# A change to a kernel

A Trainium2 kernel in Tile for eight cores. Each change is traced through the code before it is run; then its result is given, and at the end why.

## The inputs

From the reference program:

~~~python
kernel_name = 'mk_perceiver_d1_seqx_r8_1e314c'
~~~

The reference program's inputs, by name, type and shape, before any split over the cores:

~~~text
x: bfloat16 [1, 128, 512]
ctx_4096: bfloat16 [1, 2048, 512]
L0_xattn_Wq: bfloat16 [512, 512]
L0_xattn_Wk: bfloat16 [512, 128]
L0_xattn_Wv: bfloat16 [512, 128]
L0_xattn_Wo: bfloat16 [512, 512]
L0_attn_in_proj_w: bfloat16 [18560, 512]
L0_attn_conv_w: bfloat16 [10240, 1, 4]
L0_attn_conv_b: bfloat16 [10240]
L0_attn_dt_bias: bfloat16 [128]
L0_attn_D: bfloat16 [128]
L0_attn_norm_w: bfloat16 [8192]
L0_attn_out_proj_w: bfloat16 [512, 8192]
L0_ffn_W_gate: bfloat16 [512, 8]
L0_ffn_b_gate: bfloat16 [8]
L0_ffn_W_e: bfloat16 [8, 512, 512]
L0_ffn_b_e: bfloat16 [8, 512]
~~~

## The kernel

This version passes the check below.

~~~python
import concourse.bass as bass
from concourse import mybir
DT = mybir.dt
BF = DT.bfloat16
F32 = DT.float32
A = mybir.ActivationFunctionType
ALU = mybir.AluOpType
X = mybir.AxisListType.X
C8 = ("core_a", "core_b", "hbm")
G = [list(range(8))]
SAFE = 75.0
def input_shard_spec():
    return {
        "ctx_4096": (None, C8, None),
        "L0_xattn_Wq": (None, C8),
        "L0_attn_dt_bias": (C8,),
        "L0_attn_D": (C8,),
        "L0_attn_norm_w": (C8,),
        "L0_attn_out_proj_w": (None, C8),
        "L0_ffn_W_e": (None, None, C8),
        "L0_ffn_b_e": (None, C8),
    }
def kernel(tc, ins, outs):
    with tc.sbuf_pool(name="sb", bufs=1) as sb, tc.psum_pool(name="ps", bufs=1) as ps:
        with tc.manual_schedule():
            body(tc, ins, outs, sb, ps)
def body(tc, ins, outs, sb, ps):
    nc = tc.nc
    V, S, P, T = nc.vector, nc.scalar, nc.gpsimd, nc.tensor
    out = outs[0]
    def after(inst, on, why):
        tc.add_manual_dep(
            inst.ins,
            on.ins.name,
            mybir.DependencyInfo(mybir.DependencyClass.Sync, mybir.DependencyReason.DATA),
            reason=why,
        )
    def tile(name, shape, dtype=BF):
        return sb.tile(shape, dtype, name=name)
    def bank(b, name, shape, dtype=F32):
        return ps.tile(list(shape), dtype, name=name, offset=b * 2048)
    mbank = bank(7, "mbank", [128, 512])
    jp = mbank[:, 384:512]
    def pm(shape):
        n = 1
        for d in shape[1:]:
            n *= d
        v = mbank[0 : shape[0], 0:n]
        return v if len(shape) == 2 else v.rearrange("p (a b) -> p a b", a=shape[1])
    tcount = [0]
    def pt_(name, shape=(128, 1024), dtype=BF):
        tcount[0] += 1
        return bank(4 + tcount[0] % 2, name, shape, dtype)
    ctx = tile("ctx", [128, 2, 512])
    wk = tile("wk", [128, 4, 128])
    wv = tile("wv", [128, 4, 128])
    xs = tile("x", [128, 512])
    wq = tile("wq", [128, 4, 64])
    wo = tile("wo", [128, 4, 512])
    ctx_rows = ins["ctx_4096"][0].rearrange("(a p) d -> p a d", p=128)
    nc.sync.dma_start(out=ctx[:, 0, :], in_=ctx_rows[:, 0, :])
    nc.scalar.dma_start(out=ctx[:, 1, :], in_=ctx_rows[:, 1, :])
    nc.sync.dma_start(out=xs[:], in_=ins["x"][0])
    nc.scalar.dma_start(out=wk[:], in_=ins["L0_xattn_Wk"].rearrange("(p a) d -> p a d", a=4))
    nc.sync.dma_start(out=wv[:], in_=ins["L0_xattn_Wv"].rearrange("(p a) d -> p a d", a=4))
    nc.sync.dma_start(out=wq[:], in_=ins["L0_xattn_Wq"].rearrange("(p a) d -> p a d", a=4))
    nc.sync.dma_start(out=wo[:], in_=ins["L0_xattn_Wo"].rearrange("(a p) d -> p a d", p=128))
    S.preload_act_table_set("natural_log_exp_and_others")
    pid = nc.sync.partition_id()
    inw = ins["L0_attn_in_proj_w"]
    winx = tile("winx", [128, 8, 512])
    wing = tile("wing", [128, 8, 512])
    winbc = tile("winbc", [128, 2, 512])
    wdt = tile("wdt", [16, 512])
    cwr = tile("cwr", [10, 512])
    cbr = tile("cbr", [128, 1280])
    smr = tile("smr", [1, 32])
    nwr = tile("nwr", [8, 128])
    wop = tile("wop", [128, 4, 1024])
    we = tile("we", [128, 8, 4, 64])
    wg = tile("wg", [128, 4, 8])
    ber = tile("ber", [1, 512])
    bgr = tile("bgr", [1, 8])
    xo = tile("xo", [16, 512])
    x_rows = inw[8192:16384].rearrange("(g i p) d -> g p i d", g=8, i=8)
    g_rows = inw[0:8192].rearrange("(g i p) d -> g p i d", g=8, i=8)
    bc_rows = inw[16384:18432].rearrange("(b g p) d -> g p b d", b=2, g=8)
    dt_rows = inw[18432:18560].rearrange("(g h) d -> g h d", g=8)
    cw_ = ins["L0_attn_conv_w"]
    cb_ = ins["L0_attn_conv_b"]
    opw = ins["L0_attn_out_proj_w"].rearrange("(b p) c -> p b c", p=128)
    def load(dst, src):
        return nc.sync.dma_start(out=dst, in_=src)
    def load_rows(dst, rows, i0, n):
        return load(dst[:, i0 : i0 + n, :], rows[bass.ds(pid, 1), :, i0 : i0 + n, :][0])
    load(cwr[0:8, :], cw_[0:8192].rearrange("(g i p) o k -> g i (p o k)", g=8, i=8)[bass.ds(pid, 1)][0])
    load(cwr[8:10, :], cw_[8192:10240].rearrange("(b g p) o k -> g b (p o k)", b=2, g=8)[bass.ds(pid, 1)][0])
    junk = tile("junk", [128, 512])
    ident = tile("ident", [128, 128])
    identf = tile("identf", [128, 128], F32)
    tri = tile("tri", [128, 128])
    strict = tile("strict", [128, 128])
    onesf = tile("onesf", [128, 128], F32)
    ones = tile("ones", [128, 128])
    halfr = tile("halfr", [128, 128])
    epsc = tile("epsc", [128, 1], F32)
    epsg = tile("epsg", [128, 1], F32)
    vsnd = tile("vsnd", [128, 2, 8, 18])
    ksnd = tile("ksnd", [128, 258])
    blk = tile("blk", [128, 16])
    hid = tile("hid", [128, 128], F32)
    negA = tile("negA", [128, 16], F32)
    xpre = tile("xpre", [128, 10, 131])
    k128 = tile("k128", [128, 8, 258])
    k16 = k128[0:16]
    q128 = tile("q128", [128, 4, 128])
    q128s = tile("q128s", [128, 512])
    q16 = q128[0:16]
    V.memset(ones[:], 1.0)
    V.memset(junk[:], 0.0)
    V.memset(onesf[:], 1.0)
    V.memset(halfr[:], 0.5)
    V.memset(epsc[:], 1e-5)
    V.memset(epsg[:], 4e-5)
    V.memset(vsnd[:, :, :, 16:18], 1.0)
    V.memset(ksnd[:, 257:258], 0.0)
    V.memset(q128[:], 0.0)
    V.memset(q128s[:], 0.0)
    V.memset(k128[:], 0.0)
    P.affine_select(ident[:], ones[:], [[-1, 128]], ALU.is_equal, 0.0, base=0, channel_multiplier=1)
    P.affine_select(tri[:], ones[:], [[1, 128]], ALU.is_ge, 0.0, base=0, channel_multiplier=-1)
    P.affine_select(strict[:], ones[:], [[-1, 128]], ALU.is_gt, 0.0, base=0, channel_multiplier=1)
    P.affine_select(identf[:], onesf[:], [[-1, 128]], ALU.is_equal, 0.0, base=0, channel_multiplier=1)
    P.iota(hid[:], [[-1, 128]], base=-1, channel_multiplier=0, allow_small_or_imprecise_dtypes=True)
    pidp = nc.gpsimd.partition_id()
    pidv = nc.vector.partition_id()
    P.tensor_copy(negA[:], hid[:, bass.ds(pidp * 16, 16)])
    P.memset(xpre[:, :, 0:3], 0.0)
    P.memset(cbr[:], 0.0)
    V.tensor_reduce(blk[:], ident[:].rearrange("p (r i) -> p i r", i=16), axis=X, op=ALU.max)
    def warm(n):
        for _ in range(n):
            T.matmul(jp[:], junk[:, 0:128], junk[:, 0:128], start=True, stop=True)
    warm(16)
    ctxT = tile("ctxT", [128, 4, 256])
    cps = [pt_("ctp"), pt_("ctp")]
    for r in range(2):
        for a in range(4):
            T.transpose(
                cps[a // 2][:, (a % 2) * 256 + r * 128 : (a % 2) * 256 + r * 128 + 128], ctx[:, r, a::4], ident[:]
            )
    S.copy(ctxT[:, 0:2, :].rearrange("p a k -> p (a k)"), cps[0][:, 0:512])
    V.tensor_copy(ctxT[:, 2:4, :].rearrange("p a k -> p (a k)"), cps[1][:, 0:512])
    warm(5)
    st0 = tile("st0", [128, 6], F32)
    mv0 = tile("mv0", [128, 2], F32)
    rs0 = tile("rs0", [128, 1], F32)
    V.bn_stats(st0[:], xs[:])
    V.bn_aggr(mv0[:], st0[:])
    xcb = tile("xcb", [128, 512])
    V.tensor_scalar(xcb[:], xs[:], mv0[:, 0:1], None, op0=ALU.subtract)
    kp = bank(0, "kp", [128, 256])[:]
    vp = bank(2, "vp", [128, 256])[:]
    for a in range(4):
        T.matmul(kp, wk[:, a, :], ctxT[:, a, :], start=a == 0, stop=a == 3)
    for r in range(2):
        for a in range(4):
            T.matmul(
                vp[:, r * 128 : r * 128 + 128],
                ctxT[:, a, r * 128 : r * 128 + 128],
                wv[:, a, :],
                start=a == 0,
                stop=a == 3,
            )
    xp_ = pt_("xnp")
    for a in range(4):
        T.transpose(xp_[:, a * 128 : a * 128 + 128], xcb[:, a::4], ident[:])
    warm(8)
    V.tensor_reduce(ksnd[:, 256:257], kp, axis=X, op=ALU.max, apply_absolute_value=True)
    S.copy(ksnd[:, 0:256], kp)
    gate_in = V.tensor_copy(vsnd[:, :, :, 0:16], vp.rearrange("p (r s d) -> p r s d", r=2, s=8))
    v16 = tile("v16", [128, 8, 2, 18])
    with tc.collective(replica_groups=G, shared_outs=[k16[:], v16[:]], sems=2) as cc:
        cc.remote_dma_broadcast_einops(k16[:], ksnd[:], remote_sem=cc.sems[0], rearrange="R (S p) f -> S p R f")
        cc.remote_dma_broadcast_einops(v16[:], vsnd[:], remote_sem=cc.sems[1], rearrange="R p a S d -> S p R a d")
        kv_trig = cc.last_trigger
        cc.wait_inc(cc.sems[0], 16, acquire=[k16[:]])
        cc.wait_inc(cc.sems[1], 16, acquire=[v16[:]])
    after(load_rows(winx, x_rows, 0, 4), gate_in, "behind the k/v exchange")
    load_rows(winx, x_rows, 4, 4)
    load_rows(winbc, bc_rows, 0, 2)
    load(smr[:, 0:16], ins["L0_attn_dt_bias"][:].unsqueeze(0))
    load(smr[:, 16:32], ins["L0_attn_D"][:].unsqueeze(0))
    load(wdt[:], dt_rows[bass.ds(pid, 1)][0])
    load_rows(wing, g_rows, 0, 4)
    load(nwr[:], ins["L0_attn_norm_w"].rearrange("(i p) -> i p", p=128))
    load(cbr[0:1, 0:1024], cb_[0:8192].rearrange("(g c) -> g c", g=8)[bass.ds(pid, 1)])
    load(
        cbr[0:1, 1024:1280].rearrange("o (b c) -> o b c", b=2),
        cb_[8192:10240].rearrange("(b g c) -> g b c", b=2, g=8)[bass.ds(pid, 1)],
    )
    load_rows(wing, g_rows, 4, 4)
    load(xo[:], ins["x"][0].rearrange("(r p) d -> r p d", p=16)[bass.ds(pid, 1)][0])
    load(wop[:, 0:2, :], opw[:, 0:2, :])
    load(wop[:, 2:4, :], opw[:, 2:4, :])
    xcT = tile("xcT", [128, 4, 128])
    S.copy(xcT[:].rearrange("p a k -> p (a k)"), xp_[:, 0:512])
    S.activation(rs0[:], mv0[:, 1:2], A.Ln, bias=epsc[:])
    S.activation(rs0[:], rs0[:], A.Exp, scale=-0.5)
    cwp = pt_("cwp", (128, 4, 10))
    for j in range(4):
        T.transpose(cwp[:, j, :], cwr[:, j::4], ident[0:10, 0:10])
    qp = bank(1, "qp", [128, 64])
    for a in range(4):
        T.matmul(qp[:], xcT[:, a, :], wq[:, a, :], start=a == 0, stop=a == 3)
    qtok = tile("qtok", [128, 64])
    cw = tile("cw", [128, 4, 10], F32)
    V.tensor_scalar(cw[:], cwp[:], 0.5, None, op0=ALU.mult)
    V.tensor_scalar(qtok[:], qp[:], rs0[:, 0:1], 0.25, op0=ALU.mult, op1=ALU.mult)
    warm(5)
    qtp = [bank(3 - i, "qtp", [16, 512], BF) for i in range(2)]
    for i in range(2):
        for r in range(4):
            T.transpose(qtp[i][:, r * 128 : r * 128 + 128], qtok[:, r * 16 : r * 16 + 16], ident[:])
    warm(5)
    mq = tile("mq", [16, 1], F32)
    V.tensor_reduce(mq[:], qtp[1][:], axis=X, op=ALU.max, apply_absolute_value=True)
    wom = tile("wom", [128, 4], F32)
    wjk = tile("wjk", [128, 512])
    for a in range(4):
        if a == 1:
            S.copy(q16[:].rearrange("p r q -> p (r q)"), qtp[0][:])
        S.activation(wjk[:], wo[:, a, :], A.Copy, scale=-1.0 / 512, accum_out=wom[:, a : a + 1])
    q128f = q128[:].rearrange("p r q -> p (r q)")
    q16f = q16[:].rearrange("p r q -> p (r q)")
    mk = tile("mk", [16, 1], F32)
    V.tensor_reduce(mk[:], k16[:, :, 256], axis=X, op=ALU.max)
    bp = pm([128, 1])
    safe = tile("safe", [128, 1], F32)
    flag = tile("flag", [1, 1], DT.int32)
    wxT = tile("wxT", [128, 8, 4, 128])
    wgT = tile("wgT", [128, 8, 4, 128])
    wbcT = tile("wbcT", [128, 2, 4, 128])
    wdtT = tile("wdtT", [128, 4, 16])
    woT = tile("woT", [128, 8, 512])
    woc = tile("woc", [128, 4, 512])
    nw = tile("nw", [128, 8], F32)
    smb = tile("smb", [128, 32], F32)
    diagw = tile("diagw", [128, 10, 4, 128])
    def tr_rows(src, dst, i0, later=False):
        tp = pt_("wtp")
        for i in range(2):
            for a in range(4):
                o = (i * 4 + a) * 128
                T.transpose(tp[:, o : o + 128], src[:, i0 + i, a * 128 : a * 128 + 128], ident[:])
        def evac():
            V.tensor_copy(dst[:, i0 : i0 + 2].rearrange("p i a c -> p (i a c)"), tp[:])
        if later:
            return evac
        evac()
    def tr_small():
        tdt = pt_("tdt", (128, 64))
        for a in range(4):
            T.transpose(tdt[:, a * 16 : a * 16 + 16], wdt[:, a * 128 : a * 128 + 128], ident[0:16, 0:16])
        V.tensor_copy(wdtT[:].rearrange("p a h -> p (a h)"), tdt[:])
        smp = pm([128, 32])
        T.matmul(smp, ones[0:1, :], smr[:], start=True, stop=True)
        V.tensor_copy(smb[:], smp)
    def tr_nw():
        nwp = pt_("nwp", (128, 8))
        T.transpose(nwp[:], nwr[:], ident[0:8, 0:8])
        V.tensor_copy(nw[:], nwp[:])
    def tr_wop(ci0, eng):
        tp = pt_("otp", (128, 2, 512))
        for i in range(2):
            for b in range(4):
                T.transpose(
                    tp[:, i, b * 128 : b * 128 + 128],
                    wop[:, b, (ci0 + i) * 128 : (ci0 + i) * 128 + 128],
                    ident[:],
                )
        for i in range(2):
            if eng[i] == "V":
                V.tensor_scalar(woT[:, ci0 + i, :], tp[:, i, :], nw[:, ci0 + i : ci0 + i + 1], None, op0=ALU.mult)
            else:
                S.activation(woT[:, ci0 + i, :], tp[:, i, :], A.Copy, scale=nw[:, ci0 + i : ci0 + i + 1])
    def diag(i):
        P.tensor_tensor(
            diagw[:, i],
            ident[:].unsqueeze(1).to_broadcast([128, 4, 128]),
            cw[:, :, i : i + 1].to_broadcast([128, 4, 128]),
            op=ALU.mult,
        )
    def woc_v(a):
        V.tensor_scalar(woc[:, a, :], wo[:, a, :], wom[:, a : a + 1], None, op0=ALU.add)
    for i in (8, 9, 0, 1, 2, 3, 4, 5, 6, 7):
        diag(i)
    o_ps = bank(6, "o_ps", [128, 4, 17])
    pts = {}
    def scores(j, kk, qq):
        sp = bank((j % 2) * 2, "sp", [128, 2, 512])
        for a in range(2):
            T.matmul(sp[:, a, :], kk[:, j, a * 128 : a * 128 + 128], qq, start=True, stop=True)
        return sp
    def expo(j, sp, scale):
        pt = sb.tile([128, 2, 512], BF, name="pt", tag="pt", bufs=3)
        S.activation(
            pt[:].rearrange("p a q -> p (a q)"), sp[:].rearrange("p a q -> p (a q)"), A.Exp, scale=scale
        )
        return pt
    def pv(j, pt):
        for a in range(2):
            for r in range(4):
                T.matmul(
                    o_ps[:, r, :],
                    pt[:, a, r * 128 : r * 128 + 128],
                    v16[:, j, a, 0:17],
                    start=(j == 0 and a == 0 and r == 0),
                    stop=(j == 7 and a == 1),
                    skip_group_check=True,
                )
    def prep(j):
        if j == 0:
            V.tensor_scalar(q128s[0:16, :], q16f, safe[0:16, 0:1], None, op0=ALU.mult)
            V.tensor_scalar(flag[:], bp[0:1, :], SAFE, None, op0=ALU.is_gt)
            tr_rows(winx, wxT, 0)
        elif j == 1:
            tr_rows(winx, wxT, 2)
        elif j == 2:
            tr_rows(winx, wxT, 4)
        elif j == 3:
            tr_rows(winx, wxT, 6)
            woc_v(0)
        elif j == 4:
            tr_rows(winbc, wbcT, 0)
            woc_v(1)
        elif j == 5:
            tr_rows(wing, wgT, 0)
            woc_v(2)
        elif j == 6:
            tr_rows(wing, wgT, 2)
            tr_small()
            tr_nw()
            woc_v(3)
    sp = scores(0, k128, q128f)
    warm(4)
    T.matmul(bp, mq[:].to_broadcast([16, 128]), mk[:], start=True, stop=True)
    V.tensor_scalar(safe[:], bp, SAFE, None, op0=ALU.is_le)
    for j in range(8):
        pt = expo(j, sp, safe[:, 0:1] if j < 2 else 1.0)
        if j < 7:
            sp = scores(j + 1, k128, q128f if j + 1 < 2 else q128s[:])
        prep(j)
        pv(j, pt)
        if j == 3:
            rv = nc.values_load(flag[0:1, 0:1], min_val=0, max_val=1)
    with tc.If(rv > 0):
        k17 = tile("k17", [17, 8, 256])
        q17 = tile("q17", [17, 512])
        nm = tile("nm", [128, 4, 17])
        mx = tile("mx", [128, 2], F32)
        V.memset(k17[:], 1.0)
        V.tensor_copy(k17[0:16], k16[:, :, 0:256])
        V.memset(q17[:], 0.0)
        V.tensor_copy(q17[0:16, :], q16f)
        V.memset(nm[:], 0.0)
        for r in range(4):
            for hf in range(2):
                sp = bank(hf * 2, "sp", [128, 2, 512])
                for i in range(2):
                    jj = hf * 4 + i * 2
                    T.matmul(
                        sp[:, i, :].rearrange("p (a k) -> p a k", a=2),
                        q16[:, r, :],
                        k16[:, jj : jj + 2, 0:256],
                        start=True,
                        stop=True,
                    )
                V.tensor_reduce(mx[:, hf : hf + 1], sp[:].rearrange("p a q -> p (a q)"), axis=X, op=ALU.max)
            V.tensor_scalar(nm[:, r, 16:17], mx[:, 0:1], mx[:, 1:2], -1.0, op0=ALU.max, op1=ALU.mult)
            qm = pm([17, 128])
            T.matmul(qm, nm[:, r, :], ident[:], start=True, stop=True)
            V.tensor_tensor(
                q17[:, r * 128 : r * 128 + 128], q17[:, r * 128 : r * 128 + 128], qm, op=ALU.add
            )
        for j in range(8):
            sp = scores(j, k17, q17[:])
            pv(j, expo(j, sp, 1.0))
    attn_snd = tile("attn_snd", [128, 64])
    rl = tile("rl", [128, 4], F32)
    V.reciprocal(rl[:], o_ps[:, :, 16])
    V.tensor_tensor(
        attn_snd[:].rearrange("p (r d) -> p r d", r=4),
        o_ps[:, :, 0:16],
        rl[:].unsqueeze(2).to_broadcast([128, 4, 16]),
        op=ALU.mult,
    )
    attnG = tile("attnG", [128, 8, 64])
    with tc.collective(replica_groups=G, shared_outs=[attnG[:]], sems=1) as cc:
        cc.remote_dma_broadcast_einops(attnG[:], attn_snd[:], remote_sem=cc.sems[0], repeat="R p f -> S p R f")
        ag_trig = cc.last_trigger
        cc.wait_inc(cc.sems[0], 16, acquire=[attnG[:]])
    after(
        load(we[:], ins["L0_ffn_W_e"].rearrange("e (p a) c -> p e a c", a=4)), ag_trig, "behind the attention gather"
    )
    load(wg[:], ins["L0_ffn_W_gate"].rearrange("(p a) e -> p a e", a=4))
    load(ber[:].rearrange("o (e c) -> o e c", e=8), ins["L0_ffn_b_e"][:].unsqueeze(0))
    load(bgr[:], ins["L0_ffn_b_gate"][:].unsqueeze(0))
    x1cp = [bank(hf, "x1cp", [128, 2, 128]) for hf in range(2)]
    for c in range(4):
        T.matmul(
            x1cp[c // 2][:, c % 2, :],
            xcb[:, c * 128 : c * 128 + 128],
            ident[:],
            start=c % 2 == 0,
            stop=False,
            skip_group_check=True,
        )
    tr_rows(wing, wgT, 4)
    tr_wop(0, "SS")
    evac_g = tr_rows(wing, wgT, 6, later=True)
    warm(2)
    attnT = tile("attnT", [128, 4, 128])
    aflat = attnG[:].rearrange("p r d -> p (r d)")
    for h in range(2):
        atp = bank(2 + h, "atp", [128, 2, 128], BF)
        for i in range(2):
            a = h * 2 + i
            T.transpose(atp[:, i, :], aflat[:, a * 128 : a * 128 + 128], ident[:])
        if h == 0:
            S.copy(attnT[:, 0:2, :], atp[:])
        else:
            V.tensor_copy(attnT[:, 2:4, :], atp[:])
    x1cT = tile("x1cT", [128, 4, 128])
    sqx = tile("sqx", [128, 4, 128])
    for dch in range(4):
        for a in range(4):
            T.matmul(
                x1cp[dch // 2][:, dch % 2, :],
                woc[:, a, dch * 128 : dch * 128 + 128],
                attnT[:, a, :],
                start=False,
                stop=a == 3,
                skip_group_check=True,
            )
    for hf in range(2):
        V.tensor_copy(x1cT[:, hf * 2 : hf * 2 + 2, :], x1cp[hf][:])
        S.activation(sqx[:, hf * 2 : hf * 2 + 2, :], x1cp[hf][:], A.Square)
    evac_g()
    vB = bank(6, "vB", [128, 129])
    bcp = bank(2, "bcp", [128, 272])
    xpp = [bank(3 + hf, "xpp", [128, 4, 128]) for hf in range(2)]
    def wcol(w, i, c):
        return w[:, i, c, :]
    def x_pe(i0, i1):
        for i in range(i0, i1):
            for a in range(4):
                T.matmul(xpp[i // 4][:, i % 4, :], wcol(wxT, i, a), x1cT[:, a, :], start=a == 0, stop=a == 3)
    for i in range(2):
        for a in range(4):
            T.matmul(bcp[:, i * 128 : i * 128 + 128], wcol(wbcT, i, a), x1cT[:, a, :], start=a == 0, stop=a == 3)
    for a in range(4):
        T.matmul(bcp[:, 256:272], x1cT[:, a, :], wdtT[:, a, :], start=a == 0, stop=a == 3)
    x_pe(0, 1)
    for a in range(4):
        T.matmul(vB[:, 128:129], sqx[:, a, :], ones[:, 0:1], start=a == 0, stop=a == 3)
    for a in range(4):
        T.matmul(vB[:, 0:128], ones[:], sqx[:, a, :], start=a == 0, stop=a == 3)
    lnv = tile("lnv", [128, 129], F32)
    rB = tile("rB", [128, 129], F32)
    S.activation(lnv[:], vB[:], A.Ln, scale=1.0 / 512, bias=epsc[:])
    S.activation(rB[:], lnv[:], A.Exp, scale=-0.5)
    rBc = rB[:, 0:128]
    x_pe(1, 8)
    z = tile("z", [128, 16], F32)
    az = tile("az", [128, 16], F32)
    ez = tile("ez", [128, 16], F32)
    lz = tile("lz", [128, 16], F32)
    dtt = tile("dtt", [128, 16], F32)
    dA = tile("dA", [128, 16], F32)
    V.scalar_tensor_tensor(z[:], bcp[:, 256:272], rB[:, 128:129], smb[:, 0:16], op0=ALU.mult, op1=ALU.add)
    V.scalar_tensor_tensor(az[:], z[:], -1.0, z[:], op0=ALU.mult, op1=ALU.min)
    S.activation(ez[:], az[:], A.Exp)
    S.activation(lz[:], ez[:], A.Ln, bias=1.0)
    S.preload_act_table_set("exp_and_others")
    V.tensor_tensor(
        xpre[:, 8:10, 3:131],
        bcp[:, 0:256].rearrange("p (i t) -> p i t", i=2),
        rBc.unsqueeze(1).to_broadcast([128, 2, 128]),
        op=ALU.mult,
    )
    hT = tile("hT", [128, 4, 128])
    P.tensor_tensor(hT[:], x1cT[:], rBc.unsqueeze(1).to_broadcast([128, 4, 128]), op=ALU.mult)
    def xpre_evac(hf):
        V.tensor_tensor(
            xpre[:, hf * 4 : hf * 4 + 4, 3:131],
            xpp[hf][:],
            rBc.unsqueeze(1).to_broadcast([128, 4, 128]),
            op=ALU.mult,
        )
    xpre_evac(0)
    V.scalar_tensor_tensor(dtt[:], z[:], 0.0, lz[:], op0=ALU.max, op1=ALU.add)
    V.tensor_scalar(dtt[:], dtt[:], 0.001, 100.0, op0=ALU.max, op1=ALU.min)
    V.tensor_tensor(dA[:], dtt[:], negA[:], op=ALU.mult)
    drhs = tile("drhs", [128, 16, 128])
    for q4 in (2, 3):
        P.tensor_tensor(
            drhs[:, q4 * 4 : q4 * 4 + 4, :],
            tri[:].unsqueeze(1).to_broadcast([128, 4, 128]),
            dA[:, q4 * 4 : q4 * 4 + 4].unsqueeze(2).to_broadcast([128, 4, 128]),
            op=ALU.mult,
        )
    def drhs_v(h0, h1):
        for h in range(h0, h1):
            V.tensor_scalar(drhs[:, h, :], tri[:], dA[:, h : h + 1], None, op0=ALU.mult)
    drhs_v(0, 2)
    xpre_evac(1)
    drhs_v(2, 8)
    Lm = tile("Lm", [128, 16, 128])
    def seg(q4):
        sg = bank((6, 5, 2, 6)[q4], "sg", [128, 512])
        T.matmul(
            sg[:],
            strict[:],
            drhs[:, q4 * 4 : q4 * 4 + 4, :].rearrange("p h l -> p (h l)"),
            start=True,
            stop=True,
        )
        S.activation(Lm[:, q4 * 4 : q4 * 4 + 4, :].rearrange("p h l -> p (h l)"), sg[:], A.Exp)
    xt = tile("xt", [128, 1024])
    xdt = tile("xdt", [128, 1024])
    xtD = tile("xtD", [128, 1024])
    th = tile("th", [128, 1024])
    up = [bank(hf, "up", [128, 512]) for hf in range(2)]
    def conv_pe(hf):
        for i in range(4):
            c = hf * 4 + i
            u = up[hf][:, i * 128 : i * 128 + 128]
            T.matmul(u, halfr[:], cbr[:, c * 128 : c * 128 + 128], start=True, stop=False)
            for j in range(4):
                T.matmul(u, xpre[:, c, j : j + 128], diagw[:, c, j, :], start=False, stop=j == 3)
    def conv_act(hf):
        lo = hf * 512
        S.activation(th[:, lo : lo + 512], up[hf][:], A.Tanh)
    def heads(t, hf):
        return t[:, hf * 512 : hf * 512 + 512].rearrange("p (h c) -> p h c", h=8)
    def conv_out(hf):
        lo = hf * 512
        V.scalar_tensor_tensor(
            xt[:, lo : lo + 512], th[:, lo : lo + 512], 1.0, up[hf][:], op0=ALU.add, op1=ALU.mult
        )
        P.tensor_tensor(
            heads(xtD, hf),
            heads(xt, hf),
            smb[:, 16 + hf * 8 : 24 + hf * 8].unsqueeze(2).to_broadcast([128, 8, 64]),
            op=ALU.mult,
        )
        V.tensor_tensor(
            heads(xdt, hf),
            heads(xt, hf),
            dtt[:, hf * 8 : hf * 8 + 8].unsqueeze(2).to_broadcast([128, 8, 64]),
            op=ALU.mult,
        )
    bcu = bank(5, "bcu", [128, 2, 128])
    bct = tile("bct", [128, 2, 128])
    bcs = tile("bcs", [128, 2, 128])
    gm = tile("gm", [128, 128])
    gtp = [bank(3 + hf, "gtp", [128, 4, 128]) for hf in range(2)]
    tg = tile("tg", [128, 8, 128])
    sg2 = tile("sg2", [128, 8, 128])
    def gate_pe(hf):
        for i in range(4):
            for a in range(4):
                T.matmul(gtp[hf][:, i, :], wcol(wgT, hf * 4 + i, a), hT[:, a, :], start=a == 0, stop=a == 3)
    def gate_act(hf):
        S.activation(tg[:, hf * 4 : hf * 4 + 4, :], gtp[hf][:], A.Tanh, scale=0.5)
    def gate_dve(hf):
        sl = slice(hf * 4, hf * 4 + 4)
        V.scalar_tensor_tensor(sg2[:, sl, :], tg[:, sl, :], 1.0, gtp[hf][:], op0=ALU.add, op1=ALU.mult)
    def mask(q4):
        V.tensor_tensor(
            Lm[:, q4 * 4 : q4 * 4 + 4, :],
            Lm[:, q4 * 4 : q4 * 4 + 4, :],
            gm[:].unsqueeze(1).to_broadcast([128, 4, 128]),
            op=ALU.mult,
        )
    for i in range(2):
        T.matmul(bcu[:, i, :], cbr[:, 1024 + i * 128 : 1152 + i * 128], halfr[:], start=True, stop=False)
        for j in range(4):
            T.matmul(bcu[:, i, :], diagw[:, 8 + i, j, :], xpre[:, 8 + i, j : j + 128], start=False, stop=j == 3)
    S.activation(bct[:], bcu[:], A.Tanh)
    V.scalar_tensor_tensor(bcs[:], bct[:], 1.0, bcu[:], op0=ALU.add, op1=ALU.mult)
    conv_pe(0)
    conv_act(0)
    gp = bank(2, "gp", [128, 128])
    T.matmul(gp[:], bcs[:, 0, :], bcs[:, 1, :], start=True, stop=True)
    V.tensor_tensor(gm[:], gp[:], tri[:], op=ALU.mult)
    seg(0)
    conv_out(0)
    seg(1)
    conv_pe(1)
    mask(0)
    mask(1)
    conv_act(1)
    seg(2)
    seg(3)
    conv_out(1)
    gate_pe(0)
    gate_act(0)
    gate_pe(1)
    gate_act(1)
    S.preload_act_table_set("natural_log_exp_and_others")
    mask(2)
    mask(3)
    gate_dve(0)
    yg = tile("yg", [128, 8, 128])
    sq = tile("sq", [128, 8, 128])
    yp = [bank(hf, "yp", [128, 4, 128]) for hf in range(2)]
    def y_pe(hf):
        for i in range(4):
            ci = hf * 4 + i
            for e in range(2):
                h = ci * 2 + e
                o = yp[hf][e * 64 : e * 64 + 64, i, :]
                T.matmul(o, xdt[:, h * 64 : h * 64 + 64], Lm[:, h, :], start=True, stop=False, skip_group_check=True)
                T.matmul(o, xtD[:, h * 64 : h * 64 + 64], ident[:], start=False, stop=True, skip_group_check=True)
    def y_out(hf):
        sl = slice(hf * 4, hf * 4 + 4)
        V.tensor_tensor(yg[:, sl, :], yp[hf][:], sg2[:, sl, :], op=ALU.mult)
        S.activation(sq[:, sl, :], yg[:, sl, :], A.Square)
    y_pe(0)
    tr_wop(2, "SS")
    y_out(0)
    gate_dve(1)
    y_pe(1)
    y_out(1)
    tr_wop(4, "SS")
    tr_wop(6, "VS")
    ssp = pm([128, 1])
    op_ = bank(6, "op", [128, 512])
    for ci in range(8):
        T.matmul(op_[:], yg[:, ci, :], woT[:, ci, :], start=ci == 0, stop=ci == 7)
        if ci == 5:
            for i in range(8):
                T.matmul(ssp, sq[:, i, :], ones[:, 0:1], start=i == 0, stop=i == 7)
    rg = tile("rg", [128, 1], F32)
    S.activation(rg[:], ssp, A.Ln, scale=1.0 / 1024, bias=epsg[:])
    S.activation(rg[:], rg[:], A.Exp, scale=-0.5)
    part = tile("part", [128, 512])
    V.tensor_scalar(part[:], op_[:], rg[:, 0:1], None, op0=ALU.mult)
    rs_in = tile("rs_in", [128, 512])
    with tc.collective(replica_groups=G, shared_outs=[rs_in[:]], sems=1) as cc:
        cc.remote_dma_broadcast_einops(rs_in[:], part[:], remote_sem=cc.sems[0], rearrange="R (S p) f -> S (R p) f")
        cc.wait_inc(cc.sems[0], 16, acquire=[rs_in[:]])
    attO = tile("attO", [128, 4, 16])
    V.tensor_copy(attO[:], attnT[:, :, bass.ds(pidv * 16, 16)])
    x2p = [bank(2 + i, "x2p", [16, 256]) for i in range(2)]
    for i in range(2):
        T.matmul(x2p[i][:], ident[0:16, 0:16], xo[:, i * 256 : i * 256 + 256], start=True, stop=False)
    for i in range(2):
        for a in range(4):
            T.matmul(x2p[i][:], attO[:, a, :], wo[:, a, i * 256 : i * 256 + 256], start=False, stop=False)
    warm(4)
    for i in range(2):
        T.matmul(x2p[i][:], blk[:], rs_in[:, i * 256 : i * 256 + 256], start=False, stop=True)
    warm(20)
    st2 = tile("st2", [16, 2, 6], F32)
    mv2 = tile("mv2", [16, 2], F32)
    rs2 = tile("rs2", [16, 1], F32)
    nm2 = tile("nm2", [16, 1], F32)
    for i in range(2):
        V.bn_stats(st2[:, i, :], x2p[i][:])
    V.bn_aggr(mv2[:], st2[:])
    S.activation(rs2[:], mv2[:, 1:2], A.Ln, bias=epsc[0:16, :])
    S.activation(rs2[:], rs2[:], A.Exp, scale=-0.5)
    V.scalar_tensor_tensor(nm2[:], mv2[:, 0:1], -1.0, rs2[:], op0=ALU.mult, op1=ALU.mult)
    h2 = tile("h2", [16, 512])
    x2b = tile("x2b", [16, 512])
    V.tensor_scalar(h2[:, 0:256], x2p[0][:], mv2[:, 0:1], rs2[:, 0:1], op0=ALU.subtract, op1=ALU.mult)
    S.activation(h2[:, 256:512], x2p[1][:], A.Identity, scale=rs2[:, 0:1], bias=nm2[:, 0:1])
    for i in range(2):
        S.copy(x2b[:, i * 256 : i * 256 + 256], x2p[i][:])
    h2p = pt_("h2p", (128, 4, 16))
    for a in range(4):
        T.transpose(h2p[:, a, :], h2[:, a::4], ident[0:16, 0:16])
    h2s = tile("h2s", [128, 64])
    V.tensor_copy(h2s[:].rearrange("p (t a) -> p a t", a=4), h2p[:])
    h2G = tile("h2G", [128, 8, 64])
    x2G = tile("x2G", [128, 512])
    with tc.collective(replica_groups=G, shared_outs=[h2G[:], x2G[:]], sems=2) as cc:
        cc.remote_dma_broadcast_einops(h2G[:], h2s[:], remote_sem=cc.sems[0], repeat="R p f -> S p R f")
        cc.remote_dma_broadcast_einops(x2G[:], x2b[:], remote_sem=cc.sems[1], repeat="R p f -> S (R p) f")
        cc.wait_inc(cc.sems[0], 16, acquire=[h2G[:]])
        cc.wait_inc(cc.sems[1], 16, acquire=[x2G[:]])
    h2f = h2G[:].rearrange("p r f -> p (r f)")
    lgp = bank(1, "lgp", [128, 8])
    T.matmul(lgp[:], ones[0:1, :], bgr[:], start=True, stop=False)
    ep = bank(0, "ep", [128, 512])
    T.matmul(ep[:], ones[0:1, :], ber[:], start=True, stop=False)
    warm(16)
    for a in range(4):
        T.matmul(lgp[:], h2f[:, a::4], wg[:, a, :], start=False, stop=a == 3)
    for a in range(4):
        T.matmul(
            ep[:].rearrange("p (e c) -> p e c", e=8),
            h2f[:, a::4],
            we[:, :, a, :],
            start=False,
            stop=a == 3,
        )
    m8 = tile("m8", [128, 8], F32)
    lg = tile("lg", [128, 8], F32)
    wsel = tile("wsel", [128, 8], F32)
    V.tensor_copy(lg[:], lgp[:])
    V.max(m8[:], lg[:])
    V.tensor_scalar(wsel[:], lg[:], m8[:, 1:2], 0.5, op0=ALU.is_ge, op1=ALU.mult)
    ye = tile("ye", [128, 8, 64])
    V.scalar_tensor_tensor(
        ye[:],
        ep[:].rearrange("p (e c) -> p e c", e=8),
        0.0,
        wsel[:].unsqueeze(2).to_broadcast([128, 8, 64]),
        op0=ALU.max,
        op1=ALU.mult,
    )
    yo = bank(2, "yo", [128, 64])
    for e in range(8):
        T.matmul(yo[:], ident[:], ye[:, e, :], start=e == 0, stop=e == 7)
    osnd = tile("osnd", [128, 64])
    V.tensor_tensor(osnd[:], yo[:], x2G[:, bass.ds(pidv * 64, 64)], op=ALU.add)
    og = tile("og", [128, 8, 64])
    with tc.collective(replica_groups=G, shared_outs=[og[:]], sems=1) as cc:
        cc.remote_dma_broadcast_einops(og[:], osnd[:], remote_sem=cc.sems[0], repeat="R p f -> S p R f")
        cc.wait_inc(cc.sems[0], 16, acquire=[og[:]])
    nc.sync.dma_start(out=out[0], in_=og[:].rearrange("p r c -> p (r c)"))
~~~

## The check

Each version is built for the chip and then run in the instruction-level simulator with its race detector on. The run must end, and the outputs must be finite and agree with the reference within bounds. A version can fail by a data race, a semaphore race, a deadlock, NaN or inf, wrong values, a read of memory that it has not written, or a refusal by the build. The simulator fills memory that was never written with NaN and refuses most reads of bytes that still belong to an earlier tile. Tile gives a tile its slot at its first write; tiles of one tag take their slots in the order in which the code first writes them, while other ready work may be reordered; a deadlock over slots is found when the kernel is built. The race detector takes semaphore waits and drains, with what follows from them, as order. Queue order serves between TensorE's matmuls and transposes, except in the row-tile case below; on another engine it does not order a compute instruction's write after an earlier compute instruction's read, whatever the distance. It also counts as data races, when nothing orders them, two engines on one PSUM bank and 32-partition quadrant, reads included; two matmuls from different row tiles of one tiling mode into one bank and quadrant; and two Pool instructions in which different Q7 cores both read or both write the same 16 partitions, the cores being counted from each operand's start partition. A wait on an engine's compute instruction covers its earlier compute instructions. Most reads of SBUF or PSUM bytes last written under another tensor's name are refused, padding included.

## Change 1, to the kernel above

~~~diff
--- before.py
+++ after.py
@@ -157,6 +157,8 @@
     rs0 = tile("rs0", [128, 1], F32)
     V.bn_stats(st0[:], xs[:])
     V.bn_aggr(mv0[:], st0[:])
+    S.activation(rs0[:], mv0[:, 1:2], A.Ln, bias=epsc[:])
+    S.activation(rs0[:], rs0[:], A.Exp, scale=-0.5)
     xcb = tile("xcb", [128, 512])
     V.tensor_scalar(xcb[:], xs[:], mv0[:, 0:1], None, op0=ALU.subtract)
     kp = bank(0, "kp", [128, 256])[:]
@@ -205,8 +207,6 @@
     load(wop[:, 2:4, :], opw[:, 2:4, :])
     xcT = tile("xcT", [128, 4, 128])
     S.copy(xcT[:].rearrange("p a k -> p (a k)"), xp_[:, 0:512])
-    S.activation(rs0[:], mv0[:, 1:2], A.Ln, bias=epsc[:])
-    S.activation(rs0[:], rs0[:], A.Exp, scale=-0.5)
     cwp = pt_("cwp", (128, 4, 10))
     for j in range(4):
         T.transpose(cwp[:, j, :], cwr[:, j::4], ident[0:10, 0:10])
@@ -224,17 +224,18 @@
             T.transpose(qtp[i][:, r * 128 : r * 128 + 128], qtok[:, r * 16 : r * 16 + 16], ident[:])
     warm(5)
     mq = tile("mq", [16, 1], F32)
+    mk = tile("mk", [16, 1], F32)
+    V.tensor_reduce(mk[:], k16[:, :, 256], axis=X, op=ALU.max)
     V.tensor_reduce(mq[:], qtp[1][:], axis=X, op=ALU.max, apply_absolute_value=True)
     wom = tile("wom", [128, 4], F32)
     wjk = tile("wjk", [128, 512])
-    for a in range(4):
-        if a == 1:
-            S.copy(q16[:].rearrange("p r q -> p (r q)"), qtp[0][:])
+    def wo_mean(a):
         S.activation(wjk[:], wo[:, a, :], A.Copy, scale=-1.0 / 512, accum_out=wom[:, a : a + 1])
+    wo_mean(0)
+    S.copy(q16[:].rearrange("p r q -> p (r q)"), qtp[0][:])
+    wo_mean(1)
     q128f = q128[:].rearrange("p r q -> p (r q)")
     q16f = q16[:].rearrange("p r q -> p (r q)")
-    mk = tile("mk", [16, 1], F32)
-    V.tensor_reduce(mk[:], k16[:, :, 256], axis=X, op=ALU.max)
     bp = pm([128, 1])
     safe = tile("safe", [128, 1], F32)
     flag = tile("flag", [1, 1], DT.int32)
@@ -270,8 +271,8 @@
         nwp = pt_("nwp", (128, 8))
         T.transpose(nwp[:], nwr[:], ident[0:8, 0:8])
         V.tensor_copy(nw[:], nwp[:])
-    def tr_wop(ci0, eng):
-        tp = pt_("otp", (128, 2, 512))
+    def tr_wop(ci0, eng, bk=None, later=False):
+        tp = pt_("otp", (128, 2, 512)) if bk is None else bank(bk, "otp", (128, 2, 512), BF)
         for i in range(2):
             for b in range(4):
                 T.transpose(
@@ -279,11 +280,15 @@
                     wop[:, b, (ci0 + i) * 128 : (ci0 + i) * 128 + 128],
                     ident[:],
                 )
-        for i in range(2):
+        def evac(i):
             if eng[i] == "V":
                 V.tensor_scalar(woT[:, ci0 + i, :], tp[:, i, :], nw[:, ci0 + i : ci0 + i + 1], None, op0=ALU.mult)
             else:
                 S.activation(woT[:, ci0 + i, :], tp[:, i, :], A.Copy, scale=nw[:, ci0 + i : ci0 + i + 1])
+        if later:
+            return evac
+        evac(0)
+        evac(1)
     def diag(i):
         P.tensor_tensor(
             diagw[:, i],
@@ -319,6 +324,7 @@
                     stop=(j == 7 and a == 1),
                     skip_group_check=True,
                 )
+    evac_h = []
     def prep(j):
         if j == 0:
             V.tensor_scalar(q128s[0:16, :], q16f, safe[0:16, 0:1], None, op0=ALU.mult)
@@ -336,15 +342,15 @@
             woc_v(1)
         elif j == 5:
             tr_rows(wing, wgT, 0)
-            woc_v(2)
         elif j == 6:
             tr_rows(wing, wgT, 2)
             tr_small()
             tr_nw()
-            woc_v(3)
+        elif j == 7:
+            evac_h.append(tr_rows(wing, wgT, 4, later=True))
     sp = scores(0, k128, q128f)
+    T.matmul(bp, mq[:].to_broadcast([16, 128]), mk[:], start=True, stop=True)
     warm(4)
-    T.matmul(bp, mq[:].to_broadcast([16, 128]), mk[:], start=True, stop=True)
     V.tensor_scalar(safe[:], bp, SAFE, None, op0=ALU.is_le)
     for j in range(8):
         pt = expo(j, sp, safe[:, 0:1] if j < 2 else 1.0)
@@ -406,6 +412,8 @@
     load(wg[:], ins["L0_ffn_W_gate"].rearrange("(p a) e -> p a e", a=4))
     load(ber[:].rearrange("o (e c) -> o e c", e=8), ins["L0_ffn_b_e"][:].unsqueeze(0))
     load(bgr[:], ins["L0_ffn_b_gate"][:].unsqueeze(0))
+    wo_mean(2)
+    wo_mean(3)
     x1cp = [bank(hf, "x1cp", [128, 2, 128]) for hf in range(2)]
     for c in range(4):
         T.matmul(
@@ -416,10 +424,12 @@
             stop=False,
             skip_group_check=True,
         )
-    tr_rows(wing, wgT, 4)
+    evac_h[0]()
     tr_wop(0, "SS")
+    woc_v(2)
     evac_g = tr_rows(wing, wgT, 6, later=True)
-    warm(2)
+    woc_v(3)
+    warm(6)
     attnT = tile("attnT", [128, 4, 128])
     aflat = attnG[:].rearrange("p r d -> p (r d)")
     for h in range(2):
@@ -443,10 +453,12 @@
                 stop=a == 3,
                 skip_group_check=True,
             )
+    evac_w = tr_wop(2, "VS", 5, True)
     for hf in range(2):
         V.tensor_copy(x1cT[:, hf * 2 : hf * 2 + 2, :], x1cp[hf][:])
         S.activation(sqx[:, hf * 2 : hf * 2 + 2, :], x1cp[hf][:], A.Square)
     evac_g()
+    evac_w(0)
     vB = bank(6, "vB", [128, 129])
     bcp = bank(2, "bcp", [128, 272])
     xpp = [bank(3 + hf, "xpp", [128, 4, 128]) for hf in range(2)]
@@ -461,7 +473,6 @@
             T.matmul(bcp[:, i * 128 : i * 128 + 128], wcol(wbcT, i, a), x1cT[:, a, :], start=a == 0, stop=a == 3)
     for a in range(4):
         T.matmul(bcp[:, 256:272], x1cT[:, a, :], wdtT[:, a, :], start=a == 0, stop=a == 3)
-    x_pe(0, 1)
     for a in range(4):
         T.matmul(vB[:, 128:129], sqx[:, a, :], ones[:, 0:1], start=a == 0, stop=a == 3)
     for a in range(4):
@@ -471,7 +482,8 @@
     S.activation(lnv[:], vB[:], A.Ln, scale=1.0 / 512, bias=epsc[:])
     S.activation(rB[:], lnv[:], A.Exp, scale=-0.5)
     rBc = rB[:, 0:128]
-    x_pe(1, 8)
+    x_pe(0, 8)
+    evac_w(1)
     z = tile("z", [128, 16], F32)
     az = tile("az", [128, 16], F32)
     ez = tile("ez", [128, 16], F32)
@@ -499,6 +511,7 @@
             op=ALU.mult,
         )
     xpre_evac(0)
+    xpre_evac(1)
     V.scalar_tensor_tensor(dtt[:], z[:], 0.0, lz[:], op0=ALU.max, op1=ALU.add)
     V.tensor_scalar(dtt[:], dtt[:], 0.001, 100.0, op0=ALU.max, op1=ALU.min)
     V.tensor_tensor(dA[:], dtt[:], negA[:], op=ALU.mult)
@@ -513,12 +526,12 @@
     def drhs_v(h0, h1):
         for h in range(h0, h1):
             V.tensor_scalar(drhs[:, h, :], tri[:], dA[:, h : h + 1], None, op0=ALU.mult)
-    drhs_v(0, 2)
-    xpre_evac(1)
-    drhs_v(2, 8)
+    def drhs_s(h0, h1):
+        for h in range(h0, h1):
+            S.activation(drhs[:, h, :], tri[:], A.Copy, scale=dA[:, h : h + 1])
     Lm = tile("Lm", [128, 16, 128])
     def seg(q4):
-        sg = bank((6, 5, 2, 6)[q4], "sg", [128, 512])
+        sg = bank((5, 6, 2, 5)[q4], "sg", [128, 512])
         T.matmul(
             sg[:],
             strict[:],
@@ -561,7 +574,7 @@
             dtt[:, hf * 8 : hf * 8 + 8].unsqueeze(2).to_broadcast([128, 8, 64]),
             op=ALU.mult,
         )
-    bcu = bank(5, "bcu", [128, 2, 128])
+    bcu = bank(6, "bcu", [128, 2, 128])
     bct = tile("bct", [128, 2, 128])
     bcs = tile("bcs", [128, 2, 128])
     gm = tile("gm", [128, 128])
@@ -589,29 +602,30 @@
         for j in range(4):
             T.matmul(bcu[:, i, :], diagw[:, 8 + i, j, :], xpre[:, 8 + i, j : j + 128], start=False, stop=j == 3)
     S.activation(bct[:], bcu[:], A.Tanh)
+    drhs_s(0, 3)
+    drhs_v(3, 4)
     V.scalar_tensor_tensor(bcs[:], bct[:], 1.0, bcu[:], op0=ALU.add, op1=ALU.mult)
+    drhs_v(4, 8)
     conv_pe(0)
     conv_act(0)
+    conv_pe(1)
     gp = bank(2, "gp", [128, 128])
     T.matmul(gp[:], bcs[:, 0, :], bcs[:, 1, :], start=True, stop=True)
     V.tensor_tensor(gm[:], gp[:], tri[:], op=ALU.mult)
     seg(0)
     conv_out(0)
     seg(1)
-    conv_pe(1)
-    mask(0)
-    mask(1)
     conv_act(1)
+    gate_pe(0)
+    conv_out(1)
     seg(2)
     seg(3)
-    conv_out(1)
-    gate_pe(0)
     gate_act(0)
     gate_pe(1)
     gate_act(1)
     S.preload_act_table_set("natural_log_exp_and_others")
-    mask(2)
-    mask(3)
+    for q4 in range(4):
+        mask(q4)
     gate_dve(0)
     yg = tile("yg", [128, 8, 128])
     sq = tile("sq", [128, 8, 128])
@@ -628,26 +642,31 @@
         sl = slice(hf * 4, hf * 4 + 4)
         V.tensor_tensor(yg[:, sl, :], yp[hf][:], sg2[:, sl, :], op=ALU.mult)
         S.activation(sq[:, sl, :], yg[:, sl, :], A.Square)
+    evac_4 = tr_wop(4, "SS", 5, True)
     y_pe(0)
-    tr_wop(2, "SS")
     y_out(0)
     gate_dve(1)
+    evac_4(0)
+    evac_4(1)
     y_pe(1)
     y_out(1)
-    tr_wop(4, "SS")
-    tr_wop(6, "VS")
+    tr_wop(6, "VS", 2)
     ssp = pm([128, 1])
-    op_ = bank(6, "op", [128, 512])
-    for ci in range(8):
-        T.matmul(op_[:], yg[:, ci, :], woT[:, ci, :], start=ci == 0, stop=ci == 7)
-        if ci == 5:
-            for i in range(8):
-                T.matmul(ssp, sq[:, i, :], ones[:, 0:1], start=i == 0, stop=i == 7)
+    op_ = [bank(6 - i, "op", [128, 256]) for i in range(2)]
+    for i in range(2):
+        for ci in range(8):
+            T.matmul(
+                op_[i][:], yg[:, ci, :], woT[:, ci, i * 256 : i * 256 + 256], start=ci == 0, stop=ci == 7
+            )
+        if i == 0:
+            for c in range(8):
+                T.matmul(ssp, sq[:, c, :], ones[:, 0:1], start=c == 0, stop=c == 7)
     rg = tile("rg", [128, 1], F32)
     S.activation(rg[:], ssp, A.Ln, scale=1.0 / 1024, bias=epsg[:])
     S.activation(rg[:], rg[:], A.Exp, scale=-0.5)
     part = tile("part", [128, 512])
-    V.tensor_scalar(part[:], op_[:], rg[:, 0:1], None, op0=ALU.mult)
+    V.tensor_scalar(part[:, 0:256], op_[0][:], rg[:, 0:1], None, op0=ALU.mult)
+    S.activation(part[:, 256:512], op_[1][:], A.Copy, scale=rg[:, 0:1])
     rs_in = tile("rs_in", [128, 512])
     with tc.collective(replica_groups=G, shared_outs=[rs_in[:]], sems=1) as cc:
         cc.remote_dma_broadcast_einops(rs_in[:], part[:], remote_sem=cc.sems[0], rearrange="R (S p) f -> S (R p) f")
@@ -660,7 +679,6 @@
     for i in range(2):
         for a in range(4):
             T.matmul(x2p[i][:], attO[:, a, :], wo[:, a, i * 256 : i * 256 + 256], start=False, stop=False)
-    warm(4)
     for i in range(2):
         T.matmul(x2p[i][:], blk[:], rs_in[:, i * 256 : i * 256 + 256], start=False, stop=True)
     warm(20)
@@ -695,19 +713,21 @@
     h2f = h2G[:].rearrange("p r f -> p (r f)")
     lgp = bank(1, "lgp", [128, 8])
     T.matmul(lgp[:], ones[0:1, :], bgr[:], start=True, stop=False)
-    ep = bank(0, "ep", [128, 512])
-    T.matmul(ep[:], ones[0:1, :], ber[:], start=True, stop=False)
-    warm(16)
+    ep = [bank((0, 4)[i], "ep", [128, 256]) for i in range(2)]
+    for i in range(2):
+        T.matmul(ep[i][:], ones[0:1, :], ber[:, i * 256 : i * 256 + 256], start=True, stop=False)
+    warm(14)
     for a in range(4):
         T.matmul(lgp[:], h2f[:, a::4], wg[:, a, :], start=False, stop=a == 3)
-    for a in range(4):
-        T.matmul(
-            ep[:].rearrange("p (e c) -> p e c", e=8),
-            h2f[:, a::4],
-            we[:, :, a, :],
-            start=False,
-            stop=a == 3,
-        )
+    for i in range(2):
+        for a in range(4):
+            T.matmul(
+                ep[i][:].rearrange("p (e c) -> p e c", e=4),
+                h2f[:, a::4],
+                we[:, i * 4 : i * 4 + 4, a, :],
+                start=False,
+                stop=a == 3,
+            )
     m8 = tile("m8", [128, 8], F32)
     lg = tile("lg", [128, 8], F32)
     wsel = tile("wsel", [128, 8], F32)
@@ -715,17 +735,18 @@
     V.max(m8[:], lg[:])
     V.tensor_scalar(wsel[:], lg[:], m8[:, 1:2], 0.5, op0=ALU.is_ge, op1=ALU.mult)
     ye = tile("ye", [128, 8, 64])
-    V.scalar_tensor_tensor(
-        ye[:],
-        ep[:].rearrange("p (e c) -> p e c", e=8),
-        0.0,
-        wsel[:].unsqueeze(2).to_broadcast([128, 8, 64]),
-        op0=ALU.max,
-        op1=ALU.mult,
-    )
     yo = bank(2, "yo", [128, 64])
-    for e in range(8):
-        T.matmul(yo[:], ident[:], ye[:, e, :], start=e == 0, stop=e == 7)
+    for i in range(2):
+        V.scalar_tensor_tensor(
+            ye[:, i * 4 : i * 4 + 4, :],
+            ep[i][:].rearrange("p (e c) -> p e c", e=4),
+            0.0,
+            wsel[:, i * 4 : i * 4 + 4].unsqueeze(2).to_broadcast([128, 4, 64]),
+            op0=ALU.max,
+            op1=ALU.mult,
+        )
+        for e in range(i * 4, i * 4 + 4):
+            T.matmul(yo[:], ident[:], ye[:, e, :], start=e == 0, stop=e == 7)
     osnd = tile("osnd", [128, 64])
     V.tensor_tensor(osnd[:], yo[:], x2G[:, bass.ds(pidv * 64, 64)], op=ALU.add)
     og = tile("og", [128, 8, 64])
~~~

### Trace

1. Hunks in order.
 - The two `rs0` activations move up to follow `bn_aggr`.
 - `mk` reduces before `mq`. `wo_mean(a)` replaces the loop; trips 0 and 1 stay, 2 and 3 move after the attention gather.
 - `tr_wop` gains `bk` and `later`.
 - `prep(5)` and `prep(6)` lose `woc_v(2)` and `woc_v(3)`. `prep(7)` transposes `wing` rows 4 and 5 with a deferred copy.
 - The `bp` matmul moves ahead of `warm(4)` (bank 7).
 - `evac_h[0]()`, `woc_v(2)`, `woc_v(3)` and `warm(6)` follow the gather.
 - `tr_wop(2, "VS", 5, True)` is deferred in bank 5. `x_pe(0, 8)` becomes one call.
 - `xpre_evac(1)` comes earlier. `drhs_s` is new on ScalarE.
 - The `sg` banks become 5, 6, 2, 5 and `bcu` moves to bank 6. The convolution, gate and mask order changes.
 - `tr_wop(4)` uses bank 5 deferred, `tr_wop(6)` bank 2. `op_` splits over banks 6 and 5, and `part` is written by two engines.
 - `ep` splits over banks 0 and 4, `ye` into halves. One `warm(4)` goes and one shrinks.

2. `rs0` early. It reads `mv0[:, 1:2]`, written by `V.bn_aggr(mv0[:], st0[:])` just above, and `epsc`, set by `V.memset(epsc[:], 1e-5)` far above. The Ln/Exp set is preloaded before it. The reader, `qtok`, comes later. Closed.

3. `mk` before `mq`: can VectorE block for ever on `k16`? The line `cc.wait_inc(cc.sems[0], 16, acquire=[k16[:]])` needs every core's `ksnd`, written before the collective on all cores by `S.copy(ksnd[:, 0:256], kp)` and the reduce. No core's k/v send depends on `mk` or `mq`, so there is no cycle.

4. `wo_mean`. Columns 0 and 1 of `wom` are written before the score loop and read by `woc_v(0)` at j=3 and `woc_v(1)` at j=4. Columns 2 and 3 are written by `wo_mean(2)` and `wo_mean(3)`, and only later read by `woc_v(2)` and `woc_v(3)`. The matmuls reading `woc[:, a, ...]` for a=2,3 stand after both. Does anything read `woc[:, 2]` earlier? The only reader is the `dch` loop. All four columns are in place.

5. The rotating banks. `tcount` picks bank 4 + count%2.
 - Counts 1 to 4 (ctp, ctp, xnp, cwp): banks 5, 4, 5, 4.
 - j=0 to 5 give counts 5 to 10: 5, 4, 5, 4, 5, 4.
 - j=6 takes 11 (bank 5), `tdt` 12 (4), `nwp` 13 (5).
 - The new j=7 call is 14, bank 4. `tdt` was already copied out by `V.tensor_copy(wdtT...)`.
 - `tr_wop(0)` is 15, bank 5. `evac_g`'s tile is 16, bank 4.
 Does count 16 overwrite the pending count 14? `evac_h[0]()` stands before `evac_g = tr_rows(wing, wgT, 6, later=True)`, so the copy of rows 4 and 5 precedes in program order. The branch uses banks 0 to 3, 6 and 7 only, so the tile pending across it in bank 4 is untouched. `prep` is not called inside the branch, so `evac_h` holds exactly one entry. `h2p` is count 17, bank 5.

6. Bank 5, onward. `tr_wop(0, "SS")` is read at once; then `otp` for ci 2,3; `evac_w(0)` on VectorE; `evac_w(1)` on ScalarE after `x_pe(0, 8)`; then `sg` for q4=0, `sg` for q4=3, `otp` for ci 4,5, `op_[1]`, `h2p`. Every last read precedes the next tile's first write in the text: `evac_w(1)` before `seg(0)`, `seg(0)`'s Exp before `seg(3)`, that Exp before `evac_4 = ...`, and `evac_4(1)` before the `op_` loop. So no slot wait points forward.
 Could VectorE and ScalarE reading the two halves of one `otp` collide? Collisions are per bank and quadrant, reads included, as the Trainium skill's PSUM page states. Both read the same tile, and Tile serializes same-bank pairs of two engines within a tensor. That orders `evac_w(0)` with `evac_w(1)`, and likewise the "VS" pair of `tr_wop(6)`.

7. Banks 6, 2, 3, 4.
 - Bank 6: `o_ps`, `vB` (read by `lnv`), `bcu` (read by `bct` and `bcs`), `sg` for q4=1, `op_[0]`. `bcs` precedes `seg(1)`.
 - Bank 2: `atp`, `bcp` (read by `z` and by `xpre[:, 8:10]`), `gp` (read by `gm`), `sg` for q4=2, `otp` for 6,7, `x2p[0]`, `yo`. Each is read out first.
 - Bank 3: `atp`, `xpp[0]`, `gtp[0]`, `x2p[1]`. `xpre_evac(0)` precedes `gate_pe(0)`.
 - Bank 4: `evac_g`'s tile, `xpp[1]`, `gtp[1]`, `ep[1]`. `evac_g()` precedes `x_pe(0, 8)`, `xpre_evac(1)` precedes `gate_pe(1)`, and `gate_dve(1)` precedes `ep`.

8. Banks 0 and 1. `up[1]` is written by `conv_pe(1)` before `conv_out(0)`, in its own bank. `yp` starts in `y_pe(0)`, after `conv_out(1)` has read `up[1]`. `ep[0]` follows `y_out(0)`. Clear.

9. Bank 7. `bp` is now written before four `warm` matmuls with `start=True` into columns 384 to 511. Do they spoil column 0? The PSUM page says such a start clears bits, not data, and `bp` is one complete `start=True, stop=True` matmul, so its value stays. `safe` reads it after the warms; both lie in tile `mbank`, so the bank tracking orders TensorE against VectorE. `bp` has K=16 and warm K=128, so they are not two row tiles of one mode. For `ssp`, the eight accumulating matmuls run with no `warm` among them.

10. `drhs` coverage. `drhs_s(0, 3)` gives heads 0 to 2, `drhs_v(3, 4)` head 3, `drhs_v(4, 8)` heads 4 to 7; Pool's `for q4 in (2, 3)` gives 8 to 15. `seg(0)` and `seg(1)` stand after all of them. `S.activation(..., A.Copy, scale=dA[:, h : h + 1])` has an SBUF fp32 `[128, 1]` scale, legal, and Copy works in any set. `dA` is written earlier by VectorE. `tri` times `dA` is the same product.

11. `conv_pe(1)` needs `xpre` chunks 4 to 7, written by the now earlier `xpre_evac(1)`. The masks run after all four `seg` calls and after `gm`, before `y_pe(0)`. Tanh and Exp still fall between the two preloads.

12. `woT`: calls with ci0 = 0, 2, 4, 6 and `evac(0)`/`evac(1)` fill 0 to 7 once each; the closure takes `i` as a parameter and its own `tp`. `nw` comes from `tr_nw()` at j=6. All evacuations precede the `op_` matmuls.

13. `op_`: i=0 takes columns 0 to 255, i=1 256 to 511; each bank has its own start at ci=0. VectorE reads bank 6 and ScalarE bank 5, different banks. `part` is fully written before the collective, whose send depends on both writers.

14. `ep`: `ber` columns i*256 match experts 4i to 4i+3 at 64 each; `we[:, i*4:i*4+4, a, :]` is `[128, 4, 64]`, 256 columns. The `ye` halves cover e=0..3 and 4..7, and `yo` starts at e=0 and stops at 7. The warms in between are in bank 7, so the open groups in banks 0, 1 and 4 keep their bits.

15. Weighing. No tile is added in SBUF, every deferred read stands before the next owner of its bank, and no sum changes its terms. The riskiest new access is the late ScalarE read `evac_w(1)` of bank 5; it is closed by its place before `seg(0)` and by the same-tile ordering with `evac_w(0)`. The forecast is a pass; the residue is a bank pair left unordered by bookkeeping that is not printed.

Verdict before the run: it passes the check (chance of passing: 88 in 100).

### Result

The version passed the check.

## Why change 1 passed

A near version deadlocked:

~~~text
concourse.bass_interp.DeadlockException: Deadlock detected!
Tile otp_1033 (needed by I-1034, InstMatmult from kernel.py::278) is waiting for a slot of tag 'offset=8192 bytes=2048 bufs=1 align_bytes=32' of pool 'ps' (bufs=1); all of that tag's slots are held by gtp_903.
If the tiles on a line above must be live at the same time, raise bufs= for their tag or give some of them another tag.
If tiles on the same bytes must be live at the same time, give one of them other bytes, for example with offset= or a larger ring window.
Core 0, ins I-1035, InstMatmult from kernel.py::278 deadlocked waiting for instruction I-1034, InstMatmult from kernel.py::278 to start in instruction I-1035
[cut]
~~~

From that version to this one:

~~~diff
--- before.py
+++ after.py
@@ -272,6 +272,6 @@
         T.transpose(nwp[:], nwr[:], ident[0:8, 0:8])
         V.tensor_copy(nw[:], nwp[:])
-    def tr_wop(ci0, eng, later=False):
-        tp = pt_("otp", (128, 2, 512))
+    def tr_wop(ci0, eng, bk=None, later=False):
+        tp = pt_("otp", (128, 2, 512)) if bk is None else bank(bk, "otp", (128, 2, 512), BF)
         for i in range(2):
             for b in range(4):
@@ -454,5 +454,5 @@
                 skip_group_check=True,
             )
-    evac_w = tr_wop(2, "VS", later=True)
+    evac_w = tr_wop(2, "VS", 5, True)
     for hf in range(2):
         V.tensor_copy(x1cT[:, hf * 2 : hf * 2 + 2, :], x1cp[hf][:])
@@ -532,5 +532,5 @@
     Lm = tile("Lm", [128, 16, 128])
     def seg(q4):
-        sg = bank((6, 5, 2, 6)[q4], "sg", [128, 512])
+        sg = bank((5, 6, 2, 5)[q4], "sg", [128, 512])
         T.matmul(
             sg[:],
@@ -575,5 +575,5 @@
             op=ALU.mult,
         )
-    bcu = bank(5, "bcu", [128, 2, 128])
+    bcu = bank(6, "bcu", [128, 2, 128])
     bct = tile("bct", [128, 2, 128])
     bcs = tile("bcs", [128, 2, 128])
@@ -643,5 +643,5 @@
         V.tensor_tensor(yg[:, sl, :], yp[hf][:], sg2[:, sl, :], op=ALU.mult)
         S.activation(sq[:, sl, :], yg[:, sl, :], A.Square)
-    evac_4 = tr_wop(4, "SS", later=True)
+    evac_4 = tr_wop(4, "SS", 5, True)
     y_pe(0)
     y_out(0)
@@ -651,5 +651,5 @@
     y_pe(1)
     y_out(1)
-    tr_wop(6, "VS")
+    tr_wop(6, "VS", 2)
     ssp = pm([128, 1])
     op_ = [bank(6 - i, "op", [128, 256]) for i in range(2)]
~~~

The easiest place to break is `evac_4 = tr_wop(4, "SS", 5, True)`, issued before `y_pe(0)`. Under `tc.manual_schedule()` its transposes stand ahead of the y matmuls on TensorE. They may start only when the bank's earlier tile has had its last read.

In bank 5 that tile is the `sg` of `seg(3)`, read by that call's Exp, which needs nothing from `y_pe(0)`. The `5` keeps this right.

The near version wrote `evac_4 = tr_wop(4, "SS", later=True)`, so `pt_` chose the bank. There `tr_wop(0, "SS")` is count 15, `evac_g` 16, `tr_wop(2, "VS", later=True)` 17 and this call 18, which gives bank 4, byte offset 8192. The message names that offset and `gtp_903` as holder: `gtp[1]`, from `bank(3 + hf, ...)`. Its last reader is `gate_dve(1)`, which follows `y_out(0)` on VectorE; `y_out(0)` needs `y_pe(0)`, queued behind the waiting transposes. That closes the cycle.

That a tile takes its slot at its first write is stated in the check, and that it waits while another tile holds the slot is in the message; that the holder lets go only after its last access is how Tile releases a tile. The queue cycle comes from the code. In the original kernel the `tr_wop` calls here followed `y_pe(0)`.

On a chip. No chip run of this version is shown, and a pass in the simulator leaves that open.

The trace in hindsight. The forecast was right. Step 6 decided it: it lists bank 5's owners in order and finds that each last read stands before the next first write, naming the Exp of `seg(3)` before `evac_4 = ...`. Step 7 adds that `gate_dve(1)` is the read that frees bank 4. Step 5's counts, recounted, hold: 14 in bank 4, 15 in bank 5, 16 in bank 4, `h2p` 17 in bank 5. The trace did not say what bank 4 would have done at `evac_4`. The pass settles, for the simulator and the paths that ran, step 15's doubt about a bank pair left unordered.

To carry over. When a PSUM write is hoisted ahead of other matmuls in a manually ordered kernel, find the bank's previous tile and its last reader, and check that this reader does not depend on a matmul queued behind the hoisted one. Where a rotating counter picks the bank, recount it after every added call.
